# A change to a kernel

A Trainium2 kernel in Tile for eight cores. Each change is traced through the code before it is run; then its result is given, and at the end why.

## The inputs

From the reference program:

~~~python
kernel_name = 'mk_prb_d1_jaxref_r8_ab6775'
_drawn_inputs = setup_float32
def setup_float32(seed: int=0):
    np.random.seed(seed)
    _w = jnp.asarray
    def _L0_attn_setup():
        import jax, jax.numpy as jnp
        import numpy as np
        NUM_HEADS = 16
        PAD_ID = 0.0
        key = jax.random.key(0)
        ks = jax.random.split(key, 9)
        B, T, C = (2, 256, 128)
        x = jax.random.normal(ks[0], (B, T, C), dtype=jnp.float32)
        lim = (6.0 / (C + C)) ** 0.5
        def w(k):
            return jax.random.uniform(k, (C, C), dtype=jnp.float32, minval=-lim, maxval=lim)
        def b(k):
            return jax.random.uniform(k, (C,), dtype=jnp.float32)
        return {'x': x, 'wq_w': w(ks[1]), 'wq_b': b(ks[2]), 'wk_w': w(ks[3]), 'wk_b': b(ks[4]), 'wv_w': w(ks[5]), 'wv_b': b(ks[6]), 'wo_w': w(ks[7]), 'wo_b': b(ks[8])}
    _L0_attn_in = _L0_attn_setup()
    def _L0_ffn_setup():
        import jax, jax.numpy as jnp
        import numpy as np
        N_EXP = 8
        TOP_K = 2
        CAPACITY_FACTOR = 1.25
        key = jax.random.key(0)
        ks = jax.random.split(key, 5)
        B, T, D = (4, 128, 128)
        H = 4 * D
        E = N_EXP
        x = jax.random.normal(ks[0], (B, T, D), jnp.float32)
        gate_w = jax.random.normal(ks[1], (D, E), jnp.float32) * 0.02
        c_fc = jax.random.normal(ks[2], (E, D, H), jnp.float32) * 0.02
        fc_bias = jnp.zeros((E, 1, H), jnp.float32)
        c_proj = jax.random.normal(ks[3], (E, H, D), jnp.float32) * 0.02
        proj_bias = jnp.zeros((E, 1, D), jnp.float32)
        return dict(x=x, gate_w=gate_w, c_fc=c_fc, fc_bias=fc_bias, c_proj=c_proj, proj_bias=proj_bias)
    _L0_ffn_in = _L0_ffn_setup()
    _d = {'L0_attn_x': _L0_attn_in['x'], 'L0_attn_wq_w': _L0_attn_in['wq_w'], 'L0_attn_wq_b': _L0_attn_in['wq_b'], 'L0_attn_wk_w': _L0_attn_in['wk_w'], 'L0_attn_wk_b': _L0_attn_in['wk_b'], 'L0_attn_wv_w': _L0_attn_in['wv_w'], 'L0_attn_wv_b': _L0_attn_in['wv_b'], 'L0_attn_wo_w': _L0_attn_in['wo_w'], 'L0_attn_wo_b': _L0_attn_in['wo_b'], 'L0_ffn_gate_w': _L0_ffn_in['gate_w'], 'L0_ffn_c_fc': _L0_ffn_in['c_fc'], 'L0_ffn_fc_bias': _L0_ffn_in['fc_bias'], 'L0_ffn_c_proj': _L0_ffn_in['c_proj'], 'L0_ffn_proj_bias': _L0_ffn_in['proj_bias']}
    _x0 = _d['L0_attn_x']
    _d['L0_attn_x'] = jax.random.normal(jax.random.fold_in(jax.random.key(0), 1), (8, 512, 128), dtype=_x0.dtype)
    del _x0
    return _d
def setup_float32(seed=0):
    import zlib
    import numpy as np
    out = dict(_drawn_inputs(seed))
    spreads = {'L0_ffn_fc_bias': (0.0, 0.625), 'L0_ffn_proj_bias': (0.0, 0.1)}
    factors = {'L0_attn_wk_b': 8.0}
    for name, (base, spread) in spreads.items():
        noise = np.random.default_rng([zlib.crc32(name.encode()), seed]).standard_normal(out[name].shape)
        drawn = base * np.exp(spread * noise) if base else spread * noise
        out[name] = jnp.asarray(drawn.astype(out[name].dtype))
    for name, factor in factors.items():
        out[name] = (out[name] * factor).astype(out[name].dtype)
    return out
def setup_inputs():
    return {k: jnp.asarray(v).astype(jnp.bfloat16) for k, v in setup_float32(0).items()}
~~~

## The kernel

This version passes the check below.

~~~python
from contextlib import ExitStack
import numpy as np
import concourse.bass as bass
import concourse.tile as tile
from concourse import mybir
from concourse.libnrt import (
    PhysicalAddress,
    get_dma_mask_from_physical,
    logical_to_physical_core_id,
)
F32 = mybir.dt.float32
BF = mybir.dt.bfloat16
U32 = mybir.dt.uint32
F16 = mybir.dt.float16
ALU = mybir.AluOpType
ACTF = mybir.ActivationFunctionType
AX = mybir.AxisListType
ET = mybir.EngineType
GROUPS = [list(range(8))]
ALL = ("core_a", "core_b", "hbm")
C0 = 192
HC = C0 // 2
NS = 8 * C0
def input_shard_spec():
    return {"L0_attn_x": (ALL, None, None)}
def b3(ap, shape, pat, **kw):
    return ap.rearrange(pat, **kw).to_broadcast(shape)
def kernel(tc, ins, outs):
    nc = tc.nc
    x = ins["L0_attn_x"]
    out = outs[0]
    CAP = 1280.0
    SCALE = 8 ** -0.5
    V_ = nc.vector
    G_ = nc.gpsimd
    A_ = nc.scalar
    T_ = nc.tensor
    lt = np.zeros((8, 8), np.float32)
    for p in range(8):
        lt[p, :p] = 1.0
    lt_dram = nc.inline_tensor(lt, name="lt_tab")
    yd = nc.dram_tensor("yd", [NS, 128], BF)
    with (
        tc.sbuf_pool(name="const", bufs=1) as cp,
        tc.sbuf_pool(name="work", bufs=1) as wp,
        tc.sbuf_pool(name="pp", bufs=4) as pp,
        tc.psum_pool(name="psS", bufs=2) as psS,
        tc.psum_pool(name="psV", bufs=2) as psV,
        tc.psum_pool(name="psM", bufs=2) as psM,
        tc.manual_schedule(),
        ExitStack() as stack,
    ):
        Y = wp.tile([HC, 16, 128], BF, name="Y")
        Yg = wp.tile([128, 2, 4, 128], BF, name="Yg")
        xgT = wp.tile([128, NS], BF, name="xgT")
        fin = [wp.tile([128, 256], BF, name=f"fin{h}") for h in range(2)]
        acc = wp.tile([128, 4, 128], F32, name="acc")
        NG = 12
        units = [("x", n) for n in range(NG)] + [("g", e) for e in range(8)] + [("x", n) for n in range(NG, 32)]
        live = {}
        pvs = {}
        def pre_unit(u):
            if u >= len(units):
                return
            kind, n = units[u]
            S = psS.tile([128, 4, 256], F32, name="S", tag="S")
            live[u] = [S, None]
            if kind == "x":
                j, g, kt = n // 8, n % 8 // 4, n % 4
                for i in range(2):
                    T_.matmul(S[:, 2 * i:2 * i + 2, :].rearrange("p a b -> p (a b)"),
                              lhsT=KM[2 * g + i][:, 128 * kt:128 * (kt + 1)], rhs=QM[:, :, 128 * j:128 * (j + 1)],
                              start=True, stop=True)
            else:
                for t in range(4):
                    T_.matmul(S[:, t, 0:C0], lhsT=W1[:, n, t:512:4], rhs=xgT[:, C0 * n:C0 * (n + 1)],
                              start=True, stop=True)
        def act_unit(u):
            kind, n = units[u]
            S = live[u][0]
            if kind == "x":
                P = pp.tile([128, 8, 128], BF, name="P", tag="P")
                A_.activation(P[:].rearrange("p h q -> p (h q)"), S[:].rearrange("p a b -> p (a b)"), ACTF.Exp, scale=SCALE)
            else:
                P = pp.tile([128, 4, C0], BF, name="H", tag="H")
                A_.activation(P[:], S[:, :, 0:C0], ACTF.Gelu)
            live[u][1] = P
        def post_unit(u):
            kind, n = units[u]
            P = live.pop(u)[1]
            if kind == "x":
                j, g, kt = n // 8, n % 8 // 4, n % 4
                if n % 8 == 0:
                    pvs[j] = psV.tile([128, 16, 9], F32, name="pv", tag="pv")
                for i in range(8):
                    h = 8 * g + i
                    T_.matmul(pvs[j][:, h, :], lhsT=P[:, i, :], rhs=V[:, kt, h, :],
                              start=(n % 8 == 0 and i == 0), stop=(kt == 3), skip_group_check=True)
            else:
                if n % 2 == 0:
                    pvs["y"] = psM.tile([HC, 4, 128], F32, name="y", tag="m")
                y = pvs["y"]
                for hf in range(2):
                    for t in range(4):
                        T_.matmul(y[:, 2 * (n % 2) + hf, :], lhsT=P[:, t, HC * hf:HC * (hf + 1)], rhs=W2[:, n, t, :],
                                  start=(t == 0), stop=(t == 3))
                if n % 2 == 1:
                    e2 = n // 2
                    V_.tensor_tensor(Y[:, 4 * e2:4 * e2 + 4, :].rearrange("p (e f) d -> p e f d", f=2),
                                     y[:].rearrange("p (e f) d -> p e f d", f=2),
                                     b3(pb[:, 2 * e2:2 * e2 + 2, :], [HC, 2, 2, 128], "p e (o d) -> p e o d", o=1), op=ALU.add)
                    nc.sync.dma_start(out=yd[4 * HC * e2:4 * HC * (e2 + 1), :].rearrange("(c p) d -> p c d", p=HC),
                                      in_=Y[:, 4 * e2:4 * e2 + 4, :])
        ot = {}
        def fin1(j):
            pv = pvs[j]
            rec = wp.tile([128, 16], F32, name=f"rec{j}")
            V_.reciprocal(rec[:], pv[:, :, 8])
            o = wp.tile([128, 16, 8], BF, name=f"o{j}")
            V_.tensor_tensor(o[:], pv[:, :, 0:8], b3(rec[:], [128, 16, 8], "p (h o) -> p h o", o=1), op=ALU.mult)
            ot[j] = o
        def fin2(j):
            pso = psM.tile([128, 128], BF, name="pso", tag="m")
            T_.transpose(pso[:], ot[j][:].rearrange("p h d -> p (h d)"), ident[:])
            oT = wp.tile([128, 128], BF, name=f"oT{j}")
            V_.tensor_scalar(oT[:], pso[:], colsT[:, 1:2], None, op0=ALU.add)
            ot[j] = oT
        def fin3(j, last):
            psa = psM.tile([128, 128], F32, name="psa", tag="m")
            T_.matmul(psa[:], lhsT=ot[j][:], rhs=WT[:, 3, :], start=True, stop=True)
            o_ = fin[j // 2][:, 128 * (j % 2):128 * (j % 2 + 1)] if last else acc[:, j, :]
            V_.tensor_tensor(o_, acc[:, j, :], psa[:], op=ALU.add)
        eps = cp.tile([128, 1], F32, name="eps")
        V_.memset(eps[:], 1e-5)
        ones = cp.tile([128, 128], BF, name="ones")
        V_.memset(ones[:], 1.0)
        scr = cp.tile([128, 1], F32, name="scr")
        A_.activation(scr[:], eps[:], ACTF.Sqrt)
        KM = [wp.tile([128, 512], BF, name=f"KM{r}") for r in range(4)]
        QM = wp.tile([128, 4, 512], BF, name="QM")
        V_.memset(KM[0][:], 0.0)
        V_.memset(KM[1][:], 0.0)
        outbuf = [cp.tile([128, 8, 256], BF, name=f"outbuf{h}") for h in range(2)]
        V_.memset(outbuf[0][:], 0.0)
        ones1 = cp.tile([1, 128], F32, name="ones1")
        V_.memset(ones1[:], 1.0)
        ident = cp.tile([128, 128], BF, name="ident")
        G_.memset(ident[:], 0.0)
        G_.affine_select(out=ident[:], in_=ident[:], compare_op=ALU.not_equal, fill=1.0, base=0,
                         pattern=[[-1, 128]], channel_multiplier=1)
        hm = cp.tile([128, 16], F32, name="hm")
        G_.memset(hm[:], 1.0)
        G_.affine_select(out=hm[:], in_=hm[:], compare_op=ALU.is_ge, fill=0.0, base=0,
                         pattern=[[-8, 16]], channel_multiplier=1)
        G_.affine_select(out=hm[:], in_=hm[:], compare_op=ALU.is_ge, fill=0.0, base=7,
                         pattern=[[8, 16]], channel_multiplier=-1)
        hm4 = cp.tile([128, 4], F32, name="hm4")
        V_.tensor_reduce(hm4[:], hm[:].rearrange("p (r i) -> p i r", i=4), axis=AX.X, op=ALU.add)
        hx = cp.tile([128, 4, 128], BF, name="hx")
        G_.tensor_copy(hx[:], b3(hm4[:], [128, 4, 128], "p (h o) -> p h o", o=1))
        X = cp.tile([128, 4, 128], BF, name="X")
        nc.sync.dma_start(out=X[:], in_=x[:, :, :].rearrange("a (p j) c -> p (a j) c", j=4))
        W4 = [cp.tile([128, 128], BF, name=f"W4{i}") for i in range(4)]
        colb = cp.tile([128, 2], BF, name="colb")
        gw = cp.tile([128, 8], BF, name="gw")
        nc.sync.dma_start(out=W4[0][:], in_=ins["L0_attn_wq_w"][:, :])
        nc.sync.dma_start(out=W4[1][:], in_=ins["L0_attn_wk_w"][:, :])
        nc.sync.dma_start(out=colb[:, 0:1], in_=ins["L0_attn_wq_b"][:].rearrange("(c o) -> c o", o=1))
        nc.sync.dma_start(out=W4[2][:], in_=ins["L0_attn_wv_w"][:, :])
        nc.sync.dma_start(out=gw[:], in_=ins["L0_ffn_gate_w"][:, :])
        nc.sync.dma_start(out=W4[3][:], in_=ins["L0_attn_wo_w"][:, :])
        nc.sync.dma_start(out=colb[:, 1:2], in_=ins["L0_attn_wv_b"][:].rearrange("(c o) -> c o", o=1))
        W1 = cp.tile([128, 8, 512], BF, name="W1")
        W1b = cp.tile([128, 8, 512], BF, name="W1b")
        nc.sync.dma_start(out=W1[127:128, :, :], in_=ins["L0_ffn_fc_bias"][:, :, :].rearrange("e o h -> o e h"))
        for h in range(2):
            sl = slice(4 * h, 4 * h + 4)
            nc.sync.dma_start(out=W1[0:127, sl, :], in_=ins["L0_ffn_c_fc"][sl, 0:127, :].rearrange("e d h -> d e h"))
            nc.sync.dma_start(out=W1b[0:127, sl, :],
                              in_=ins["L0_ffn_c_fc"][sl, 127:128, :].rearrange("e o h -> o e h").broadcast_to([127, 4, 512]))
        pst = psV.tile([128, 2, 4, 128], BF, name="pst", tag="pv")
        pK = psV.tile([128, 384], F32, name="pK", tag="pv")
        psw = psM.tile([128, 4, 128], BF, name="psw", tag="m")
        pA = psM.tile([128, 296], F32, name="pA", tag="m")
        st = wp.tile([128, 4, 6], F32, name="st")
        mv = wp.tile([128, 4, 2], F32, name="mv")
        rstd = wp.tile([128, 4], F32, name="rstd")
        ve = wp.tile([128, 4], F32, name="ve")
        xn = wp.tile([128, 4, 128], BF, name="xn")
        xT = wp.tile([128, 512], BF, name="xT")
        xnT = wp.tile([128, 512], BF, name="xnT")
        qT = wp.tile([128, 512], BF, name="qT")
        colsT = cp.tile([128, 2], F32, name="colsT")
        WT = cp.tile([128, 4, 128], BF, name="WT")
        S48 = [128, 4, 8]
        S248 = [128, 2, 4, 8]
        pre = wp.tile(S248, F32, name="pre")
        w = psS.tile([128, 512], F32, name="w", tag="S")
        def warmup(n):
            for _ in range(n):
                T_.matmul(w[:, 0:128], lhsT=ones[:], rhs=ones[:], start=True, stop=True)
        def qmask(i):
            V_.tensor_scalar(QM[:, i, 128:512], qT[:, 128:512], hm4[:, i:i + 1], None, op0=ALU.mult)
        def kmask(r):
            V_.tensor_copy(KM[r][32 * r:32 * r + 32, :], kb[32 * r:32 * r + 32, :])
        def norm(j, eng=V_):
            eng.tensor_scalar(xn[:, j, :], X[:, j, :], mv[:, j, 0:1], rstd[:, j:j + 1],
                              op0=ALU.subtract, op1=ALU.mult)
            if j < 3:
                T_.transpose(pst[:, 1, j, :], xn[:, j, :], ident[:])
        warmup(17)
        for j in range(4):
            T_.transpose(pst[:, 0, j, :], X[:, j, :], ident[:])
        for i in range(2):
            T_.transpose(psw[:, i, :], W4[i][:], ident[:])
        warmup(10)
        V_.bn_stats(st[:, 0, :], X[:, 0, :])
        V_.bn_aggr(mv[:, 0, :], st[:, 0, :])
        A_.activation(ve[:, 0:1], mv[:, 0, 1:2], ACTF.Sqrt, bias=eps[:], scale=1.0)
        A_.copy(WT[:, 0:2, :], psw[:, 0:2, :])
        for j in range(1, 4):
            V_.bn_stats(st[:, j, :], X[:, j, :])
        V_.reciprocal(rstd[:, 0:1], ve[:, 0:1])
        norm(0)
        T_.transpose(psw[:, 2, :], W4[2][:], ident[:])
        warmup(2)
        for j in range(1, 4):
            V_.bn_aggr(mv[:, j, :], st[:, j, :])
        A_.activation(ve[:, 1:4], mv[:, 1:4, 1], ACTF.Sqrt, bias=eps[:], scale=1.0)
        A_.copy(xT[:], pst[:, 0, :, :].rearrange("p a b -> p (a b)"))
        A_.copy(WT[:, 2, :], psw[:, 2, :])
        V_.tensor_copy(colsT[:, 0:1], colb[:, 0:1])
        V_.tensor_copy(xnT[:, 0:128], pst[:, 1, 0, :])
        for i in range(2):
            T_.matmul(pA[:, 128 * i:128 * (i + 1)], lhsT=WT[:, i, :], rhs=xnT[:, 0:128], start=True, stop=True)
        psg = pA[:, 256:296].rearrange("p (j e) -> p j e", e=8)
        for j in range(4):
            T_.matmul(psg[:, j, :], lhsT=xT[:, 128 * j:128 * (j + 1)], rhs=gw[:], start=True, stop=True)
        T_.matmul(psg[:, 4, :], lhsT=ones[:], rhs=gw[:], start=True, stop=True)
        A_.activation(qT[:, 0:128], pA[:, 0:128], ACTF.Identity, bias=colsT[:, 0:1], scale=1.0)
        for r in range(2):
            A_.copy(KM[r][32 * r:32 * r + 32, 0:128], pA[32 * r:32 * r + 32, 128:256])
        A_.activation(scr[:], ve[:, 1:2], ACTF.Exp, scale=0.0)
        V_.memset(pre[:, :, 0, :], 0.0)
        V_.reciprocal(rstd[:, 1:4], ve[:, 1:4])
        norm(1)
        norm(2)
        norm(3, G_)
        T_.transpose(pst[:, 1, 3, :], xn[:, 3, :], ident[:])
        T_.transpose(psw[:, 3, :], W4[3][:], ident[:])
        V_.tensor_tensor(QM[:, :, 0:128], b3(qT[:, 0:128], [128, 4, 128], "p (o q) -> p o q", o=1), hx[:], op=ALU.mult)
        pre_unit(0)
        V_.tensor_copy(WT[:, 3, :], psw[:, 3, :])
        V_.tensor_copy(xnT[:, 128:512], pst[:, 1, 1:4, :].rearrange("p a b -> p (a b)"))
        T_.matmul(pK[:], lhsT=WT[:, 1, :], rhs=xnT[:, 128:512], start=True, stop=True)
        for r in range(2):
            V_.tensor_copy(KM[r][32 * r:32 * r + 32, 128:256], pK[32 * r:32 * r + 32, 0:128])
        kb = wp.tile([128, 512], BF, name="kb")
        V_.tensor_copy(kb[:, 128:512], pK[:])
        for r in range(2):
            V_.tensor_copy(KM[r][32 * r:32 * r + 32, 256:512], kb[32 * r:32 * r + 32, 256:512])
        V_.tensor_copy(kb[:, 0:128], pA[:, 128:256])
        pre_unit(1)
        lg = wp.tile([128, 4, 8], F32, name="lg")
        km = wp.tile([128, 4], F32, name="km")
        V = wp.tile([128, 4, 16, 9], BF, name="V")
        V_.tensor_copy(lg[:], psg[:, 4:5, :].to_broadcast(S48))
        V_.tensor_tensor(km[:], X[:, :, 0], mv[:, :, 0], op=ALU.not_equal)
        V_.tensor_tensor(lg[:], lg[:], mv[:, :, 0:1].to_broadcast(S48), op=ALU.mult)
        V_.tensor_copy(V[:, :, :, 8], b3(km[:], [128, 4, 16], "p (j o) -> p j o", o=1))
        V_.tensor_tensor(lg[:], psg[:, 0:4, :], lg[:], op=ALU.subtract)
        psv = psM.tile([128, 4, 128], F32, name="psv", tag="m")
        for j in range(4):
            T_.matmul(psv[:, j, :], lhsT=xnT[:, 128 * j:128 * (j + 1)], rhs=WT[:, 2, :], start=True, stop=True)
        def vcols(j):
            V_.tensor_scalar(V[:, j, :, 0:8], psv[:, j, :].rearrange("p (h d) -> p h d", d=8),
                             km[:, j:j + 1], None, op0=ALU.mult)
        psq = psM.tile([128, 384], F32, name="psq", tag="m")
        T_.matmul(psq[:], lhsT=WT[:, 0, :], rhs=xnT[:, 128:512], start=True, stop=True)
        upper = cp.tile([128, 128], BF, name="upper")
        G_.affine_select(out=upper[:], in_=ones[:], compare_op=ALU.is_gt, fill=0.0, base=0,
                         pattern=[[1, 128]], channel_multiplier=-1)
        iota8 = cp.tile([128, 8], F32, name="iota8")
        G_.iota(iota8[:], pattern=[[1, 8]], base=0, channel_multiplier=0, allow_small_or_imprecise_dtypes=True)
        rowno = cp.tile([128, C0], F16, name="rowno")
        G_.iota(rowno[:], pattern=[[1, C0]], base=1, channel_multiplier=0, allow_small_or_imprecise_dtypes=True)
        bo = cp.tile([128, 128], BF, name="bo")
        nc.sync.dma_start(out=bo[:], in_=ins["L0_attn_wo_b"][:].rearrange("(o c) -> o c", o=1).broadcast_to([128, 128]))
        W2 = cp.tile([128, 8, 4, 128], BF, name="W2")
        nc.sync.dma_start(out=W2[:], in_=ins["L0_ffn_c_proj"][:, :, :].rearrange("e (p t) d -> p e t d", t=4))
        pb = cp.tile([HC, 8, 128], BF, name="pb")
        nc.sync.dma_start(out=pb[:], in_=ins["L0_ffn_proj_bias"][:, :, :].rearrange("e o d -> o e d").broadcast_to([HC, 8, 128]))
        pid = nc.sync.partition_id()
        ltm = cp.tile([128, 8], F32, name="ltm")
        nc.sync.dma_start(out=ltm[:], in_=lt_dram[bass.ds(pid, 1), :].broadcast_to([128, 8]))
        m8 = wp.tile([128, 4, 8], F32, name="m8")
        i8 = wp.tile([128, 4, 8], U32, name="i8")
        i8f = wp.tile([128, 2, 4], F32, name="i8f")
        oh = wp.tile(S248, F32, name="oh")
        tot = wp.tile([128, 2, 8], BF, name="tot")
        lower = wp.tile([128, 2, 8], F32, name="lower")
        mine = wp.tile([1, 16], F32, name="mine")
        slot = wp.tile([128, 2, 4], F32, name="slot")
        vk = wp.tile([128, 2, 4], F32, name="vk")
        gidx = wp.tile([128, 2, 4], U32, name="gidx")
        xs = wp.tile([128, 4, 128], BF, name="xs")
        G = wp.tile([128, 4, NS], BF, name="G")
        ohs = wp.tile(S48, F32, name="ohs")
        rsel = wp.tile(S48, F32, name="rsel")
        every = wp.tile([1, 8, 16], F32, name="every")
        dl = wp.tile([128, 4], F32, name="dl")
        ed = wp.tile([128, 4], F32, name="ed")
        wk = wp.tile([128, 2, 4], F32, name="wk")
        wf = wp.tile([128, 2, 4], F32, name="wf")
        for r in (2, 3):
            G_.memset(KM[r][:], 0.0)
        def w1_bias(t):
            sl = slice(2 * t, 2 * t + 2)
            G_.tensor_tensor(W1[0:127, sl, :], W1[0:127, sl, :], W1b[0:127, sl, :], op=ALU.subtract)
        G_.tensor_copy(xs[:], xn[:])
        G_.memset(xs[:, :, 127:128], 1.0)
        w1_bias(0)
        w1_bias(1)
        G_.memset(outbuf[1][:], 0.0)
        w1_bias(2)
        w1_bias(3)
        def route_a():
            for j in range(4):
                V_.max(m8[:, j, :], lg[:, j, :])
            V_.tensor_tensor(dl[:], m8[:, :, 1], m8[:, :, 0], op=ALU.subtract)
            vcols(0)
            V_.tensor_tensor(dl[:], dl[:], rstd[:], op=ALU.mult)
            for j in range(4):
                V_.max_index(i8[:, j, :], m8[:, j, :], lg[:, j, :])
            vcols(1)
            V_.tensor_copy(i8f[:].rearrange("p k j -> p j k"), i8[:, :, 0:2])
            vcols(2)
            V_.tensor_tensor(oh[:], b3(iota8[:], S248, "p (a b e) -> p a b e", a=1, b=1),
                             b3(i8f[:], S248, "p k (j o) -> p k j o", o=1), op=ALU.is_equal)
            vcols(3)
            V_.tensor_copy(pre[:, :, 1, :], oh[:, :, 0, :])
            V_.tensor_tensor(pre[:, :, 2, :], oh[:, :, 0, :], oh[:, :, 1, :], op=ALU.add)
            kmask(2)
            V_.tensor_tensor(pre[:, :, 3, :], pre[:, :, 2, :], oh[:, :, 2, :], op=ALU.add)
            kmask(3)
            V_.tensor_tensor(tot[:], pre[:, :, 3, :], oh[:, :, 3, :], op=ALU.add)
            V_.tensor_scalar(qT[:, 128:512], psq[:], colsT[:, 0:1], None, op0=ALU.add)
        def route_b():
            psc = psM.tile([128, 2, 16], F32, name="psc", tag="m")
            T_.matmul(psc[:, 0, :], lhsT=upper[:], rhs=tot[:].rearrange("p k e -> p (k e)"), start=True, stop=True)
            T_.matmul(psc[:, 1, :], lhsT=ones[:], rhs=tot[:].rearrange("p k e -> p (k e)"), start=True, stop=True)
            V_.tensor_copy(lower[:], psc[:, 0, :].rearrange("p (k e) -> p k e", k=2))
            V_.tensor_copy(mine[:], psc[0:1, 1, :])
            V_.tensor_tensor(pre[:], pre[:], b3(lower[:], S248, "p k (o e) -> p k o e", o=1), op=ALU.add)
            qmask(0)
            a48 = wp.tile(S48, F32, name="a48")
            V_.tensor_tensor(a48[:], pre[:, 0], pre[:, 1], op=ALU.add)
            V_.tensor_tensor(ohs[:], oh[:, 0], oh[:, 1], op=ALU.add)
            qmask(1)
            V_.scalar_tensor_tensor(rsel[:], a48[:], 1.0, ohs[:], op0=ALU.add, op1=ALU.mult)
            qmask(2)
            qmask(3)
        def route_c():
            tmp2 = wp.tile(S248, F32, name="tmp2")
            V_.tensor_tensor(tmp2[:], oh[:], b3(rsel[:], S248, "p (o j) e -> p o j e", o=1), op=ALU.mult)
            V_.tensor_reduce(vk[:], tmp2[:], axis=AX.X, op=ALU.add)
            V_.scalar_tensor_tensor(slot[:], i8f[:], float(C0), vk[:], op0=ALU.mult, op1=ALU.add)
            V_.tensor_scalar(vk[:], vk[:], float(C0), None, op0=ALU.is_le)
            V_.scalar_tensor_tensor(gidx[:], slot[:], 1.0, vk[:], op0=ALU.subtract, op1=ALU.mult)
        def hot(e):
            for j in range(4):
                V_.tensor_scalar(G[:, j, C0 * e:C0 * (e + 1)], rowno[:], rsel[:, j, e:e + 1], None, op0=ALU.is_equal)
        def moe_in(t):
            n = 2 * C0
            ps = psM.tile([128, n], F32, name=f"psxg{t}", tag="m")
            for j in range(4):
                T_.matmul(ps[:], lhsT=xs[:, j, :], rhs=G[:, j, n * t:n * (t + 1)], start=(j == 0), stop=(j == 3))
            V_.tensor_copy(xgT[:, n * t:n * (t + 1)], ps[:])
        def exchange(cc):
            inc = cc.remote_dma_broadcast_einops(every[:], mine[:], remote_sem=cc.sems[2], repeat="R p f -> S p R f")
            cc.wait_inc(cc.sems[2], inc, acquire=[every[:]])
            G_.tensor_tensor(acc[:], X[:], b3(bo[:], [128, 4, 128], "p (o c) -> p o c", o=1), op=ALU.add)
        def weights_a():
            A_.activation(ed[:], dl[:], ACTF.Exp)
        def weights_b():
            V_.tensor_scalar(wk[:, 1, :], ed[:], 1.0, None, op0=ALU.add)
            V_.reciprocal(wk[:, 0, :], wk[:, 1, :])
            V_.tensor_tensor(wk[:, 1, :], wk[:, 0, :], ed[:], op=ALU.mult)
            pse = psM.tile([128, 8, 16], F32, name="pse", tag="m")
            T_.matmul(pse[:].rearrange("p r e -> p (r e)"), lhsT=ones1[:], rhs=every[:].rearrange("p r e -> p (r e)"),
                      start=True, stop=True)
            cnt = wp.tile([128, 8, 16], F32, name="cnt")
            V_.tensor_tensor(cnt[:], pse[:], b3(ltm[:], [128, 8, 16], "p (r o) -> p r o", o=1), op=ALU.mult)
            base = wp.tile([128, 2, 8], F32, name="base")
            V_.tensor_reduce(base[:].rearrange("p k e -> p (k e)"), cnt[:].rearrange("p r e -> p e r"), axis=AX.X, op=ALU.add)
            tot1 = wp.tile([128, 8], F32, name="tot1")
            V_.tensor_reduce(tot1[:], pse[:, :, 0:8].rearrange("p r e -> p e r"), axis=AX.X, op=ALU.add)
            V_.tensor_tensor(base[:, 1, :], base[:, 1, :], tot1[:], op=ALU.add)
            V_.tensor_tensor(pre[:], pre[:], b3(base[:], S248, "p k (o e) -> p k o e", o=1), op=ALU.add)
            keep = wp.tile(S248, F32, name="keep")
            V_.tensor_scalar(keep[:], pre[:], CAP, None, op0=ALU.is_lt)
            V_.tensor_tensor(keep[:], keep[:], oh[:], op=ALU.mult)
            V_.tensor_reduce(wf[:], keep[:], axis=AX.X, op=ALU.add)
            V_.tensor_tensor(wf[:], wf[:], wk[:], op=ALU.mult)
            V_.tensor_tensor(wf[:], wf[:], vk[:], op=ALU.mult)
        def gather():
            for j in range(4):
                for k in range(2):
                    G_.indirect_dma_start(Yg[:, k, j, :], None, yd[:, :],
                                          bass.IndirectOffsetOnAxis(gidx[:, k, j:j + 1], 0))
        def combine(j, last):
            V_.scalar_tensor_tensor(acc[:, j, :], Yg[:, 0, j, :], wf[:, 0, j:j + 1], acc[:, j, :], op0=ALU.mult, op1=ALU.add)
            o_ = fin[j // 2][:, 128 * (j % 2):128 * (j % 2 + 1)] if last else acc[:, j, :]
            V_.scalar_tensor_tensor(o_, Yg[:, 1, j, :], wf[:, 1, j:j + 1], acc[:, j, :], op0=ALU.mult, op1=ALU.add)
        def ship(h):
            for arm in tc.SwitchCoreId([ET.Pool], n=256):
                r = arm.logical % 8
                src = logical_to_physical_core_id(arm.logical, arm.node_id_4, trn_type="TRN2")
                dst = logical_to_physical_core_id(arm.logical - r, arm.node_id_4, trn_type="TRN2")
                pa = PhysicalAddress.from_phys(dst)
                cc.remote_dma(outbuf[h][:, r, :], fin[h][:], remote_sem=cc.sems[h], pid=pa.pnc,
                              routing_id=arm.pa.rid, dma_engine_mask=get_dma_mask_from_physical(src, dst))
                if r == 0:
                    n = 0
                    for rr in range(8):
                        s2 = logical_to_physical_core_id(arm.logical + rr, arm.node_id_4, trn_type="TRN2")
                        n += bin(get_dma_mask_from_physical(s2, dst)).count("1")
                    cc.wait_inc(cc.sems[h], n, acquire=[outbuf[h][:]])
            ov = out[:, :, :].rearrange("r (p q) c -> p r (q c)", p=128)
            nc.sync.dma_start(out=ov[:, :, 256 * h:256 * (h + 1)], in_=outbuf[h][:])
        route_a()
        cc = stack.enter_context(tc.collective(replica_groups=GROUPS, sems=3,
                                               shared_outs=[every[:], outbuf[0][:], outbuf[1][:]]))
        xu = {n: u for u, (k, n) in enumerate(units) if k == "x"}
        gu = {n: u for u, (k, n) in enumerate(units) if k == "g"}
        hooks = {}
        def at(u, f, *a):
            hooks.setdefault(u, []).append((f, a))
        at(4, route_b)
        at(4, lambda: V_.tensor_copy(colsT[:, 1:2], colb[:, 1:2]))
        at(4, exchange, cc)
        for e in range(8):
            at(5 + e, hot, e)
        at(6, weights_a)
        for t in range(4):
            at(8 + 2 * t, moe_in, t)
        at(13, route_c)
        for j in range(4):
            at(xu[8 * j + 7], fin1, j)
            if j < 3:
                at(xu[8 * j + 7] + 2, fin2, j)
                at(xu[8 * j + 7] + 3, fin3, j, False)
        at(gu[4], weights_b)
        at(gu[7], gather)
        last = len(units) - 1
        at(last - 4, combine, 0, True)
        at(last - 4, combine, 1, True)
        at(last - 3, combine, 2, True)
        at(last - 3, combine, 3, False)
        at(last - 3, ship, 0)
        for u in range(len(units)):
            act_unit(u)
            pre_unit(u + 2)
            post_unit(u)
            for f, a_ in hooks.get(u, []):
                f(*a_)
        fin2(3)
        fin3(3, True)
        ship(1)
~~~

## The check

Each version is built for the chip and then run in the instruction-level simulator with its race detector on. The run must end, and the outputs must be finite and agree with the reference within bounds. A version can fail by a data race, a semaphore race, a deadlock, NaN or inf, wrong values, a read of memory that it has not written, or a refusal by the build. The simulator fills memory that was never written with NaN and refuses most reads of bytes that still belong to an earlier tile. Tile gives a tile its slot at its first write; tiles of one tag take their slots in the order in which the code first writes them, while other ready work may be reordered; a deadlock over slots is found when the kernel is built.

## Change 1, to the kernel above

~~~diff
--- before.py
+++ after.py
@@ -55,7 +55,7 @@
         xgT = wp.tile([128, NS], BF, name="xgT")
         fin = [wp.tile([128, 256], BF, name=f"fin{h}") for h in range(2)]
         acc = wp.tile([128, 4, 128], F32, name="acc")
-        NG = 12
+        NG = 15
         units = [("x", n) for n in range(NG)] + [("g", e) for e in range(8)] + [("x", n) for n in range(NG, 32)]
         live = {}
         pvs = {}
@@ -178,10 +178,11 @@
             nc.sync.dma_start(out=W1[0:127, sl, :], in_=ins["L0_ffn_c_fc"][sl, 0:127, :].rearrange("e d h -> d e h"))
             nc.sync.dma_start(out=W1b[0:127, sl, :],
                               in_=ins["L0_ffn_c_fc"][sl, 127:128, :].rearrange("e o h -> o e h").broadcast_to([127, 4, 512]))
-        pst = psV.tile([128, 2, 4, 128], BF, name="pst", tag="pv")
+        px = psS.tile([128, 2, 512], F32, name="px", tag="S")
+        pst = psV.tile([128, 4, 128], BF, name="pst", tag="pv")
         pK = psV.tile([128, 384], F32, name="pK", tag="pv")
         psw = psM.tile([128, 4, 128], BF, name="psw", tag="m")
-        pA = psM.tile([128, 296], F32, name="pA", tag="m")
+        pA = psM.tile([128, 256], F32, name="pA", tag="m")
         st = wp.tile([128, 4, 6], F32, name="st")
         mv = wp.tile([128, 4, 2], F32, name="mv")
         rstd = wp.tile([128, 4], F32, name="rstd")
@@ -195,10 +196,10 @@
         S48 = [128, 4, 8]
         S248 = [128, 2, 4, 8]
         pre = wp.tile(S248, F32, name="pre")
-        w = psS.tile([128, 512], F32, name="w", tag="S")
+        psg = px[:, 1, 0:40].rearrange("p (j e) -> p j e", e=8)
         def warmup(n):
             for _ in range(n):
-                T_.matmul(w[:, 0:128], lhsT=ones[:], rhs=ones[:], start=True, stop=True)
+                T_.matmul(pK[:, 0:128], lhsT=ones[:], rhs=ones[:], start=True, stop=True)
         def qmask(i):
             V_.tensor_scalar(QM[:, i, 128:512], qT[:, 128:512], hm4[:, i:i + 1], None, op0=ALU.mult)
         def kmask(r):
@@ -207,10 +208,10 @@
             eng.tensor_scalar(xn[:, j, :], X[:, j, :], mv[:, j, 0:1], rstd[:, j:j + 1],
                               op0=ALU.subtract, op1=ALU.mult)
             if j < 3:
-                T_.transpose(pst[:, 1, j, :], xn[:, j, :], ident[:])
+                T_.transpose(pst[:, j, :], xn[:, j, :], ident[:])
         warmup(17)
         for j in range(4):
-            T_.transpose(pst[:, 0, j, :], X[:, j, :], ident[:])
+            T_.matmul(px[:, 0, 128 * j:128 * (j + 1)], lhsT=X[:, j, :], rhs=ident[:], start=True, stop=True)
         for i in range(2):
             T_.transpose(psw[:, i, :], W4[i][:], ident[:])
         warmup(10)
@@ -226,57 +227,57 @@
         warmup(2)
         for j in range(1, 4):
             V_.bn_aggr(mv[:, j, :], st[:, j, :])
+        A_.copy(xT[:], px[:, 0, :])
         A_.activation(ve[:, 1:4], mv[:, 1:4, 1], ACTF.Sqrt, bias=eps[:], scale=1.0)
-        A_.copy(xT[:], pst[:, 0, :, :].rearrange("p a b -> p (a b)"))
-        A_.copy(WT[:, 2, :], psw[:, 2, :])
+        A_.activation(scr[:], ve[:, 1:2], ACTF.Exp, scale=0.0)
         V_.tensor_copy(colsT[:, 0:1], colb[:, 0:1])
-        V_.tensor_copy(xnT[:, 0:128], pst[:, 1, 0, :])
+        V_.tensor_copy(xnT[:, 0:128], pst[:, 0, :])
         for i in range(2):
             T_.matmul(pA[:, 128 * i:128 * (i + 1)], lhsT=WT[:, i, :], rhs=xnT[:, 0:128], start=True, stop=True)
-        psg = pA[:, 256:296].rearrange("p (j e) -> p j e", e=8)
         for j in range(4):
             T_.matmul(psg[:, j, :], lhsT=xT[:, 128 * j:128 * (j + 1)], rhs=gw[:], start=True, stop=True)
         T_.matmul(psg[:, 4, :], lhsT=ones[:], rhs=gw[:], start=True, stop=True)
-        A_.activation(qT[:, 0:128], pA[:, 0:128], ACTF.Identity, bias=colsT[:, 0:1], scale=1.0)
         for r in range(2):
             A_.copy(KM[r][32 * r:32 * r + 32, 0:128], pA[32 * r:32 * r + 32, 128:256])
-        A_.activation(scr[:], ve[:, 1:2], ACTF.Exp, scale=0.0)
-        V_.memset(pre[:, :, 0, :], 0.0)
+        A_.copy(WT[:, 2, :], psw[:, 2, :])
         V_.reciprocal(rstd[:, 1:4], ve[:, 1:4])
         norm(1)
+        V_.tensor_scalar(qT[:, 0:128], pA[:, 0:128], colsT[:, 0:1], None, op0=ALU.add)
         norm(2)
         norm(3, G_)
-        T_.transpose(pst[:, 1, 3, :], xn[:, 3, :], ident[:])
+        T_.transpose(pst[:, 3, :], xn[:, 3, :], ident[:])
         T_.transpose(psw[:, 3, :], W4[3][:], ident[:])
         V_.tensor_tensor(QM[:, :, 0:128], b3(qT[:, 0:128], [128, 4, 128], "p (o q) -> p o q", o=1), hx[:], op=ALU.mult)
         pre_unit(0)
-        V_.tensor_copy(WT[:, 3, :], psw[:, 3, :])
-        V_.tensor_copy(xnT[:, 128:512], pst[:, 1, 1:4, :].rearrange("p a b -> p (a b)"))
+        V_.tensor_copy(xnT[:, 128:512], pst[:, 1:4, :].rearrange("p a b -> p (a b)"))
         T_.matmul(pK[:], lhsT=WT[:, 1, :], rhs=xnT[:, 128:512], start=True, stop=True)
+        lg = wp.tile(S48, F32, name="lg")
+        km = wp.tile([128, 4], F32, name="km")
+        V = wp.tile([128, 4, 16, 9], BF, name="V")
+        V_.tensor_copy(lg[:], psg[:, 4:5, :].to_broadcast(S48))
+        V_.tensor_tensor(km[:], X[:, :, 0], mv[:, :, 0], op=ALU.not_equal)
+        V_.tensor_tensor(lg[:], lg[:], mv[:, :, 0:1].to_broadcast(S48), op=ALU.mult)
         for r in range(2):
             V_.tensor_copy(KM[r][32 * r:32 * r + 32, 128:256], pK[32 * r:32 * r + 32, 0:128])
+        V_.tensor_tensor(lg[:], psg[:, 0:4, :], lg[:], op=ALU.subtract)
+        pre_unit(1)
         kb = wp.tile([128, 512], BF, name="kb")
         V_.tensor_copy(kb[:, 128:512], pK[:])
         for r in range(2):
             V_.tensor_copy(KM[r][32 * r:32 * r + 32, 256:512], kb[32 * r:32 * r + 32, 256:512])
         V_.tensor_copy(kb[:, 0:128], pA[:, 128:256])
-        pre_unit(1)
-        lg = wp.tile([128, 4, 8], F32, name="lg")
-        km = wp.tile([128, 4], F32, name="km")
-        V = wp.tile([128, 4, 16, 9], BF, name="V")
-        V_.tensor_copy(lg[:], psg[:, 4:5, :].to_broadcast(S48))
-        V_.tensor_tensor(km[:], X[:, :, 0], mv[:, :, 0], op=ALU.not_equal)
-        V_.tensor_tensor(lg[:], lg[:], mv[:, :, 0:1].to_broadcast(S48), op=ALU.mult)
+        V_.tensor_copy(WT[:, 3, :], psw[:, 3, :])
         V_.tensor_copy(V[:, :, :, 8], b3(km[:], [128, 4, 16], "p (j o) -> p j o", o=1))
-        V_.tensor_tensor(lg[:], psg[:, 0:4, :], lg[:], op=ALU.subtract)
         psv = psM.tile([128, 4, 128], F32, name="psv", tag="m")
         for j in range(4):
             T_.matmul(psv[:, j, :], lhsT=xnT[:, 128 * j:128 * (j + 1)], rhs=WT[:, 2, :], start=True, stop=True)
         def vcols(j):
             V_.tensor_scalar(V[:, j, :, 0:8], psv[:, j, :].rearrange("p (h d) -> p h d", d=8),
                              km[:, j:j + 1], None, op0=ALU.mult)
-        psq = psM.tile([128, 384], F32, name="psq", tag="m")
-        T_.matmul(psq[:], lhsT=WT[:, 0, :], rhs=xnT[:, 128:512], start=True, stop=True)
+        def route_q():
+            psq = psM.tile([128, 384], F32, name="psq", tag="m")
+            T_.matmul(psq[:], lhsT=WT[:, 0, :], rhs=xnT[:, 128:512], start=True, stop=True)
+            V_.tensor_scalar(qT[:, 128:512], psq[:], colsT[:, 0:1], None, op0=ALU.add)
         upper = cp.tile([128, 128], BF, name="upper")
         G_.affine_select(out=upper[:], in_=ones[:], compare_op=ALU.is_gt, fill=0.0, base=0,
                          pattern=[[1, 128]], channel_multiplier=-1)
@@ -325,26 +326,25 @@
         w1_bias(2)
         w1_bias(3)
         def route_a():
+            vcols(0)
             for j in range(4):
                 V_.max(m8[:, j, :], lg[:, j, :])
             V_.tensor_tensor(dl[:], m8[:, :, 1], m8[:, :, 0], op=ALU.subtract)
-            vcols(0)
+            vcols(1)
             V_.tensor_tensor(dl[:], dl[:], rstd[:], op=ALU.mult)
             for j in range(4):
                 V_.max_index(i8[:, j, :], m8[:, j, :], lg[:, j, :])
-            vcols(1)
+            vcols(2)
             V_.tensor_copy(i8f[:].rearrange("p k j -> p j k"), i8[:, :, 0:2])
-            vcols(2)
+            vcols(3)
             V_.tensor_tensor(oh[:], b3(iota8[:], S248, "p (a b e) -> p a b e", a=1, b=1),
                              b3(i8f[:], S248, "p k (j o) -> p k j o", o=1), op=ALU.is_equal)
-            vcols(3)
+            kmask(2)
             V_.tensor_copy(pre[:, :, 1, :], oh[:, :, 0, :])
             V_.tensor_tensor(pre[:, :, 2, :], oh[:, :, 0, :], oh[:, :, 1, :], op=ALU.add)
-            kmask(2)
+            kmask(3)
             V_.tensor_tensor(pre[:, :, 3, :], pre[:, :, 2, :], oh[:, :, 2, :], op=ALU.add)
-            kmask(3)
             V_.tensor_tensor(tot[:], pre[:, :, 3, :], oh[:, :, 3, :], op=ALU.add)
-            V_.tensor_scalar(qT[:, 128:512], psq[:], colsT[:, 0:1], None, op0=ALU.add)
         def route_b():
             psc = psM.tile([128, 2, 16], F32, name="psc", tag="m")
             T_.matmul(psc[:, 0, :], lhsT=upper[:], rhs=tot[:].rearrange("p k e -> p (k e)"), start=True, stop=True)
@@ -436,7 +436,8 @@
         hooks = {}
         def at(u, f, *a):
             hooks.setdefault(u, []).append((f, a))
-        at(4, route_b)
+        at(1, route_q)
+        at(3, route_b)
         at(4, lambda: V_.tensor_copy(colsT[:, 1:2], colb[:, 1:2]))
         at(4, exchange, cc)
         for e in range(8):
~~~

### Trace

1. Hunks, in order.
- NG goes from 12 to 15, which moves the eight "g" units to u=15..22.
- `px` [128,2,512] F32 is new under tag "S" (two banks). `pst` shrinks to [128,4,128] BF and `pA` to 256 columns.
- `w` goes, `psg` becomes a view of `px[:, 1, 0:40]`, and warmup writes `pK[:, 0:128]`.
- `norm` transposes into `pst[:, j, :]`. The X transposes become matmuls against `ident` into `px[:, 0, ...]`.
- In the setup block, `xT` is copied from `px`, the dummy Exp moves up, the `WT[:, 2, :]` copy moves down, and qT's first block moves from ScalarE to VectorE. `V_.memset(pre[:, :, 0, :], 0.0)` is deleted. The `lg`/`km` work moves ahead of `pre_unit(1)`, the `WT[:, 3, :]` copy moves later, and psq goes into `route_q`.
- In route_a the vcols and kmask calls shift by a place and the qT line leaves.
- Hooks: `at(1, route_q)` is added and route_b goes from u=4 to u=3.

2. NG=15. Units: x0..x14 at u=0..14, g0..g7 at u=15..22, x15 at u=23, x31 at u=39. g0's first matmul is issued by pre_unit at u=13 and reads xgT[:, 0:192]. moe_in(0) is hooked at 8, so it is written. g6 is issued at u=19 and reads columns 1152 to 1343, which moe_in(3) wrote at 14. moe_in(3) reads G for e=6,7, written by hot at 11 and 12. The gather at gu[7]=22 follows route_c at 13. Each y store precedes it too, e2=3 coming in post_unit(22). These closed.

3. Tail of the units: last=39. fin1(1) is at 23, fin2 at 25, fin3 at 26. fin1(2) is at xu[23]=31, with fin2 and fin3 at 33 and 34. combine(0), combine(1) are at 35 and combine(2), combine(3) at 36, after fin3(2). fin1(3) is at 39. pv for j=1 stays open from x8 (u=8) to x15 (u=23), and pv for j=2 starts at x16 (u=24) in the slot that j=0 left at u=7. No clash.

4. Tag "S", two slots of two banks. px takes one slot, S0 the other, and S1 needs px's slot. Are px's readers all before `pre_unit(1)`? The `xT` copy is, and the three uses of psg end with `V_.tensor_tensor(lg[:], psg[:, 0:4, :], lg[:], op=ALU.subtract)`, printed just above `pre_unit(1)`. Unit 2's S comes after act_unit(0). No slot cycle.

5. Tag "pv": first writes are pK (warmup), then pst. pvs[0] is first written in post_unit(0), after the xnT copy from pst and the kb copy from pK. pK's real matmul, 384 columns with start=True, overwrites the warmup numbers. Nothing reads the warmup values.

6. Tag "m": psw, pA, psv, psq, psc. psv needs a slot that psw or pA leaves, whose last readers, the `WT[:, 3, :]` copy and the kb[:, 0:128] copy, are both printed above psv. WT[:, 2] was copied after `T_.transpose(psw[:, 2, :]...)` and before psv's matmuls. psq at hook 1 needs the other of these two slots. psc at hook 3 needs psv's slot, released by vcols(3) in route_a. During g4 (u=19) y holds one slot and pse the other, with both of y's readers following in u=20. PSUM totals 4+2+2 = 8 banks.

7. Operand checks. `px[:, 0, 128j:...]` is F32, X and ident are BF, and 4×128 columns fill one bank. Each is a single start=True matmul on its own columns, so clearing bits in the bank (the Trainium skill, "PSUM — Partial Sum Buffer") leaves finished data alone. A product with the identity gives X's bf16 values exactly. psg's five matmuls in bank 1 likewise accumulate nothing. VectorE's qT add reads one PSUM tensor and an SBUF F32 scalar `colsT[:, 0:1]`, written above. Legal.

8. qT and QM. qT[:, 128:512] is written by route_q at u=1, and the qmask calls come at u=3. x8 is issued at u=6, after QM[:, i, 128:512] exists. kmask(2) and kmask(3) in route_a precede pre_unit(4) at u=2. QM's first 128 columns use qT written just after norm(1). rstd[:, 1:4] is written before norm(1). Order holds.

9. The deleted memset: who now writes `pre[:, :, 0, :]`? The tile is [128,2,4,8], made by `pre = wp.tile(S248, F32, name="pre")`, its own name in a bufs=1 pool. Writers in the new code ahead of route_b, in order:
- route_a: `V_.tensor_copy(pre[:, :, 1, :], oh[:, :, 0, :])` writes j=1.
- `V_.tensor_tensor(pre[:, :, 2, :], oh[:, :, 0, :], oh[:, :, 1, :], ...)` writes j=2, without reading pre.
- `pre[:, :, 3, :]` comes from `pre[:, :, 2, :]` and oh.
- `tot` reads `pre[:, :, 3, :]`.
So j=0 has no writer ahead of route_b. Do any added lines bring the memset back? The added lines contain no memset at all, and the unchanged memsets name eps, ones, KM, outbuf, ones1, ident, hm and xs. None touches pre.

10. First reader of j=0: route_b at u=3, `V_.tensor_tensor(pre[:], pre[:], b3(lower[:], S248, ...), op=ALU.add)`. The input spans j=0..3, that is 2×8 F32 values per partition at j=0 that nobody wrote. The simulator holds NaN there. Could a later mask hide it? `a48` adds pre[:, 0] and pre[:, 1], and rsel = (a48+1)*ohs. NaN times 0 remains NaN, so rsel[:, 0, :] is NaN for all eight experts. vk, slot and gidx for j=0 follow, so the gather index would be nonsense as well. Nothing removes it on the way to gidx. The read itself is on every schedule, since no writer exists to be ordered before it.

11. Remaining place: hook 4's exchange sends `mine`, copied from psc[0:1, 1, :] at u=3, which depends on tot only. tot is sound, and the exchange follows route_b. `scr` Exp reads ve[:, 1:2] after the Sqrt that writes it. No second fault.

12. Weighing: the slot order, the moved Exp, psq and psg all hold. The single fault is the lost zero of `pre[:, :, 0, :]`, the exclusive prefix for the first token of each partition. It is certain and met at u=3, before any output. The forecast is a read of never-written memory at route_b's add into pre.

Verdict before the run: it reads memory that it has not written, or goes out of bounds (chance of passing: 2 in 100).

### Result

The version read memory that it had not written, or went out of bounds.

~~~text
concourse.bass_interp.WorkerFailure: Worker process crashed during simulation: 1 (exit code 1), 2 (exit code 1), 3 (exit code 1), 4 (exit code 1), 5 (exit code 1), 6 (exit code 1), 7 (exit code 1), 8 (exit code 1)
Worker 1 raised RuntimeError: Attempt to read data for sbuf tensor pre_188 (id: 46) accessed memory that's partially uninitialized
(The other workers' errors are in this exception's `raised`, and on stderr.)
~~~

## Why change 1 failed

Another version passed the same check. Against the failing version:

~~~diff
--- before.py
+++ after.py
@@ -240,6 +240,7 @@
         for r in range(2):
             A_.copy(KM[r][32 * r:32 * r + 32, 0:128], pA[32 * r:32 * r + 32, 128:256])
         A_.copy(WT[:, 2, :], psw[:, 2, :])
+        V_.memset(pre[:, :, 0, :], 0.0)
         V_.reciprocal(rstd[:, 1:4], ve[:, 1:4])
         norm(1)
         V_.tensor_scalar(qT[:, 0:128], pA[:, 0:128], colsT[:, 0:1], None, op0=ALU.add)
~~~

The message names `pre_188` as partially uninitialized. It names no instruction, but the likely reader is route_b's `V_.tensor_tensor(pre[:], pre[:], b3(lower[:], ...), op=ALU.add)`, the first line that reads all of `pre`. Change 1 deleted `V_.memset(pre[:, :, 0, :], 0.0)`. The remaining writers in route_a fill only `pre[:, :, 1, :]`, `pre[:, :, 2, :]` and `pre[:, :, 3, :]`. Of 2×4×8 = 64 values per partition, 2×8 = 16 therefore have no writer when route_b runs in hook 3. Earlier reads, such as `pre[:, :, 2, :]` and the one for `tot`, touch written columns only, which fits "partially".

The deciding rule, that a VectorE read of never-written SBUF, like this add's, is refused, comes from the check's statement and the message. The repair puts back the memset ahead of `norm(1)`. This is a cure, because 0 is the right exclusive prefix for the first of each partition's four tokens; it does not merely quiet the check.

A chip would be harmed too (not run). By the code, whatever bytes lay in `pre` would enter `a48` and `rsel`, and so the one-hot `G`, the slot and `gidx`, and also the `CAP` test. Tokens of j=0 could then be misplaced or misweighted; bytes that happened to be zero would do no harm.

The trace in hindsight. The forecast was right, by the right cause. Step 9 decided it by listing the writers of `pre` ahead of route_b and finding none for j=0; step 10 named the first reader. The result bears out step 9, since the message names `pre`; it names no instruction, so step 10's first reader rests on the code alone.

Two counts are false, and neither affects the finding. Step 4 says "the three uses of psg": the moved lines read it twice, in the `lg` copy from `psg[:, 4:5, :]` and in the subtract from `psg[:, 0:4, :]`; the multiply between them reads `lg` and `mv`. Step 6 says "both of y's readers": each `y` has one reader, the `V_.tensor_tensor` into `Y`; the store reads `Y`.

The repaired version's pass settles the slot, bank and hook order doubts of steps 2 to 8 for this check.

To carry over. When a rework deletes a memset among many moved lines, list which indices of that tile the remaining writers cover and compare them with the first whole-tile read; here three of the four j columns were covered.
